# A change to a kernel

A Trainium2 kernel in Tile. Each change is traced through the code before it is run; then its result is given, and at the end why.

## The inputs

From the reference program:

~~~python
kernel_name = 'mk_gnn_resnorm_d1_gnn_r8_3e2c7a'
_drawn_inputs = setup_inputs
def setup_inputs(seed: int=0):
    np.random.seed(seed)
    _w = jnp.asarray
    def _rec_inputs():
        import jax
        import jax.numpy as jnp
        _gk = jax.random.key(seed)
        x = -0.000202 + 1 * jax.random.normal(jax.random.fold_in(_gk, 1), (12500, 128), jnp.float32)
        _s = jax.random.randint(jax.random.fold_in(_gk, 2), (200000,), 0, 12500, jnp.int32)
        _d = jax.random.randint(jax.random.fold_in(_gk, 3), (200000,), 0, 12500, jnp.int32)
        _loop = jnp.arange(12500, dtype=jnp.int32)
        src = jnp.concatenate([_s, _d, _loop])
        dst = jnp.concatenate([_d, _s, _loop])
        _o = jnp.argsort(dst, stable=True)
        src = src[_o]
        dst = dst[_o]
        return (x, src, dst)
    x, src, dst = _rec_inputs()
    def _L0_gnn_setup():
        import jax, jax.numpy as jnp
        import numpy as np
        N_NODES = 6250
        N_EDGES = 100000
        DIM = 128
        ATTN_DIM = 64
        key = jax.random.key(seed)
        ks = jax.random.split(key, 8)
        X = jax.random.normal(ks[0], (N_NODES, DIM), dtype=jnp.float32)
        edge_index = jax.random.randint(ks[1], (2, N_EDGES), 0, N_NODES, dtype=jnp.int64)
        s = 1.0 / np.sqrt(DIM)
        sa = 1.0 / np.sqrt(ATTN_DIM)
        Wq = jax.random.uniform(ks[2], (DIM, ATTN_DIM), jnp.float32, -s, s)
        Wk = jax.random.uniform(ks[3], (DIM, ATTN_DIM), jnp.float32, -s, s)
        Wphi = jax.random.uniform(ks[4], (ATTN_DIM,), jnp.float32, -sa, sa)
        Wy_w = jax.random.uniform(ks[5], (DIM, DIM), jnp.float32, -s, s)
        Wy_b = jax.random.uniform(ks[6], (DIM,), jnp.float32, -s, s)
        We = jax.random.uniform(ks[7], (ATTN_DIM, DIM), jnp.float32, -sa, sa)
        return {'X': X, 'edge_index': edge_index, 'Wq': Wq, 'Wk': Wk, 'Wphi': Wphi, 'Wy_w': Wy_w, 'Wy_b': Wy_b, 'We': We}
    _L0_gnn_all = _L0_gnn_setup()
    _L0_gnn_in = {k: v for k, v in _L0_gnn_all.items() if k in ('Wq', 'Wk', 'Wphi', 'Wy_w', 'Wy_b', 'We')}
    del _L0_gnn_all
    return {'x': x, 'src': src, 'dst': dst, 'L0_gnn_Wq': _L0_gnn_in['Wq'], 'L0_gnn_Wk': _L0_gnn_in['Wk'], 'L0_gnn_Wphi': _L0_gnn_in['Wphi'], 'L0_gnn_Wy_w': _L0_gnn_in['Wy_w'], 'L0_gnn_Wy_b': _L0_gnn_in['Wy_b'], 'L0_gnn_We': _L0_gnn_in['We']}
def setup_inputs(seed=0):
    import zlib
    import numpy as np
    out = dict(_drawn_inputs(seed))
    spreads = {}
    factors = {}
    for name, (base, spread) in spreads.items():
        noise = np.random.default_rng([zlib.crc32(name.encode()), seed]).standard_normal(out[name].shape)
        drawn = base * np.exp(spread * noise) if base else spread * noise
        out[name] = jnp.asarray(drawn.astype(out[name].dtype))
    for name, factor in factors.items():
        out[name] = (out[name] * factor).astype(out[name].dtype)
    return out
~~~

## The kernel

This version passes the check below. Parts that the changes do not touch are left out, as marked.

~~~python
from contextlib import ExitStack
import concourse.bass as bass
import concourse.tile as tile
from concourse import bass_isa, mybir
from concourse.masks import make_identity
from concourse._compat import with_exitstack
F32 = mybir.dt.float32
BF16 = mybir.dt.bfloat16
I32 = mybir.dt.int32
AF = mybir.ActivationFunctionType
ALU = mybir.AluOpType
AX = mybir.AxisListType
PSUM = bass.MemoryType.PSUM
DRAM = bass.MemoryType.DRAM
P = 128
EPS = 1e-5
G = 4
DEEP = 12
TAIL = 9
SOON = 8
COLS = 21
LOOPS = (77, 110)
NCB = 7
ENDS = (4, 2, 1)
FAR = 256.0
NONE = -1.0e30
BEYOND = 1 << 30
CH = 1024
PAD = float.fromhex("0x1.fffffep+0")
KEY0 = 1 << 29
SPLIT = (
    ((0, 128),),
    ((32, 64), (64, 128), (0, 32)),
    ((64, 128), (0, 64)),
    ((96, 128), (0, 96)),
)
N_ACC = 2
GROUP = 6
BODY = 48
CHUNK = 7
def gnn_resnorm(tc, x, src, dst, wq, wk, wphi, wy, wyb, we, out):
    nc = tc.nc
    with tc.tile_pool(name="flag", bufs=1) as fp:
        flag = fp.tile([1, 1], I32, name="flag")
        one_pass(tc, x, src, dst, wq, wk, wphi, wy, wyb, we, out, flag)
        bad = nc.values_load(flag, min_val=0, max_val=1)
        with tc.If(bad > 0):
            general(tc, x, src, dst, wq, wk, wphi, wy, wyb, we, out)
def symmetry(nc, pool, mps, ka, kb, tmp, src, dst, nodes, ident, iota, row, bad):
    E = src.shape[0]
    C = ka.shape[1]
    LC = C.bit_length() - 1
    LP = P.bit_length() - 1
    n = E // P
    rem = E - n * P
    W = n + 1 if rem else n
    assert C == 2**LC and P == 2**LP and W < C and nodes <= 1 << 14
    for t, s in ((ka, src), (kb, dst)):
        i = t.bitcast(I32)
        nc.sync.dma_start(out=i[:, :n], in_=s[0 : n * P].rearrange("(p f) -> p f", p=P))
        if rem:
            nc.vector.memset(i[:, n : n + 1], 0)
            nc.sync.dma_start(out=i[:rem, n : n + 1], in_=s[n * P : E].unsqueeze(1))
    yield
    for c in range(0, W, CH):
        m = min(CH, W - c)
        s, d = ka.bitcast(I32)[:, c : c + m], kb.bitcast(I32)[:, c : c + m]
        lo, hi, eq = tmp[0].bitcast(I32)[:, :m], tmp[1].bitcast(I32)[:, :m], tmp[2][:, :m]
        nc.vector.tensor_tensor(lo, s, d, ALU.min)
        yield
        nc.vector.tensor_tensor(hi, s, d, ALU.max)
        yield
        nc.vector.tensor_tensor(eq, s, d, ALU.is_equal)
        yield
        nc.vector.tensor_tensor(s, s, d, ALU.is_lt)
        yield
        nc.vector.tensor_scalar(lo, lo, 15, KEY0, op0=ALU.logical_shift_left, op1=ALU.bitwise_or)
        yield
        nc.vector.scalar_tensor_tensor(
            lo, hi, 1, lo, op0=ALU.logical_shift_left, op1=ALU.bitwise_or
        )
        yield
        nc.vector.tensor_tensor(lo, lo, s, ALU.bitwise_or)
        yield
        nc.vector.scalar_tensor_tensor(
            ka[:, c : c + m], eq, PAD, tmp[0][:, :m], op0=ALU.mult, op1=ALU.max
        )
        yield
    nc.vector.memset(ka[:, W:], PAD)
    rowi = pool.tile([P, 1], I32, name="rowi")
    nc.vector.tensor_copy(rowi, row)
    biti = pool.tile([P, LP], I32, name="biti")
    for b in range(LP):
        nc.vector.tensor_scalar(
            biti[:, b : b + 1], rowi, b, 1, op0=ALU.logical_shift_right, op1=ALU.bitwise_and
        )
    sgn = pool.tile([P, LP], F32, name="sgn")
    nc.vector.tensor_scalar(sgn, biti, -2.0, 1.0, op0=ALU.mult, op1=ALU.add)
    turn = pool.tile([P, LP + 1], F32, name="turn")
    nc.vector.tensor_copy(turn[:, 0:1], sgn[:, 0:1])
    nc.vector.tensor_copy(turn[:, LP : LP + 1], sgn[:, LP - 1 : LP])
    nc.vector.tensor_tensor(turn[:, 1:LP], sgn[:, 0 : LP - 1], sgn[:, 1:LP], ALU.mult)
    yield
    cur, nxt = ka, kb
    def up(d):
        nonlocal cur, nxt
        i = cur.rearrange("p (c s d) -> p c s d", s=2, d=d)
        o = nxt.rearrange("p (c s d) -> p c s d", s=2, d=d)
        for s, op in enumerate((ALU.min, ALU.max)):
            nc.vector.tensor_tensor(o[:, :, s, :], i[:, :, 0, :], i[:, :, 1, :], op)
            yield
        cur, nxt = nxt, cur
    def both_ways(d, k):
        nonlocal cur, nxt
        pat = "p (b w c s d) -> p b w c s d"
        i = cur.rearrange(pat, w=2, s=2, d=d, c=2**k // (2 * d))
        o = nxt.rearrange(pat, w=2, s=2, d=d, c=2**k // (2 * d))
        for w in range(2):
            for s in range(2):
                op = ALU.max if s != w else ALU.min
                nc.vector.tensor_tensor(
                    o[:, :, w, :, s, :], i[:, :, w, :, 0, :], i[:, :, w, :, 1, :], op
                )
            yield
        cur, nxt = nxt, cur
    def transposed():
        nonlocal cur, nxt
        for c in range(0, C, 4 * P):
            pt = mps.tile([P, 512], F32, name="mps")
            for j in range(4):
                nc.tensor.transpose(
                    pt[:, j * P : (j + 1) * P], cur[:, c + j * P : c + (j + 1) * P], ident
                )
            nc.scalar.copy(nxt[:, c : c + 4 * P], pt)
            yield
        cur, nxt = nxt, cur
    for k in range(1, LC):
        for j in reversed(range(k)):
            yield from both_ways(2**j, k)
    for k in range(LC, LC + LP + 1):
        for c in range(0, C, C // 2):
            v = cur[:, c : c + C // 2]
            nc.scalar.activation(v, v, AF.Copy, scale=turn[:, k - LC : k - LC + 1])
            yield
        if k > LC:
            yield from transposed()
            for j in reversed(range(k - LC)):
                yield from up(2**j)
            yield from transposed()
        for j in reversed(range(LC)):
            yield from up(2**j)
    ki = cur.bitcast(I32)
    nk = C // CH
    follow = pool.tile([P, 1], I32, name="follow")
    nc.sync.dma_start(out=follow[0 : P - 1, :], in_=ki[1:P, 0:1])
    nc.sync.dma_start(out=follow[P - 1 : P, :], in_=ki[P - 1 : P, C - 1 : C])
    one = pool.tile([P, 1], I32, name="one")
    nc.vector.memset(one, 1)
    ups = pool.tile([P, nk], F32, name="ups")
    for c in range(nk):
        t = tmp[0].bitcast(I32)
        nc.vector.tensor_tensor(
            t, ki[:, c * CH : (c + 1) * CH], one.to_broadcast([P, CH]), ALU.bitwise_and
        )
        yield
        nc.vector.tensor_reduce(ups[:, c : c + 1], t, AX.X, ALU.add)
        yield
    tot = pool.tile([P, 1], F32, name="tot")
    nc.vector.tensor_reduce(tot, ups, AX.X, ALU.add)
    nc.vector.tensor_scalar(tot, tot, 2.0, -float(C), op0=ALU.mult, op1=ALU.add)
    lower = pool.tile([P, P], F32, name="lower")
    nc.vector.tensor_scalar(lower, iota, row[:, 0:1], None, op0=ALU.is_gt)
    yield
    pt = mps.tile([P, 512], F32, name="mps")
    nc.tensor.matmul(pt[:, 0:1], lhsT=lower, rhs=tot, start=True, stop=True)
    run = pool.tile([P, nk + 1], F32, name="run")
    nc.vector.tensor_copy(run[:, 0:1], pt[:, 0:1])
    yield
    off = pool.tile([P, nk], F32, name="off")
    for c in range(nk):
        a = c * CH
        di, d1, s = tmp[0].bitcast(I32), tmp[1], tmp[2]
        nc.vector.tensor_tensor(
            di, ki[:, a : a + CH], one.to_broadcast([P, CH]), ALU.bitwise_and
        )
        yield
        nc.vector.tensor_tensor(d1, di, one.to_broadcast([P, CH]), ALU.subtract)
        yield
        nc.vector.tensor_tensor_scan(s, di, d1, run[:, c : c + 1], op0=ALU.add, op1=ALU.add)
        yield
        nc.vector.tensor_copy(run[:, c + 1 : c + 2], s[:, CH - 1 : CH])
        m = CH if c < nk - 1 else CH - 1
        nc.vector.tensor_tensor(
            di[:, :m], ki[:, a : a + m], ki[:, a + 1 : a + 1 + m], ALU.bitwise_xor
        )
        if m < CH:
            nc.vector.tensor_tensor(di[:, m:], ki[:, C - 1 : C], follow, ALU.bitwise_xor)
        yield
        nc.vector.scalar_tensor_tensor(d1, di, 1.5, s, op0=ALU.is_gt, op1=ALU.mult)
        yield
        nc.vector.tensor_reduce(
            off[:, c : c + 1], d1, AX.X, ALU.max, apply_absolute_value=True
        )
        yield
    nc.vector.tensor_reduce(bad, off, AX.X, ALU.max)
    yield
@with_exitstack
def one_pass(ctx, tc, x, src, dst, wq, wk, wphi, wy, wyb, we, out, flag):
    nc = tc.nc
    N, D = x.shape
    A = wq.shape[1]
    E = src.shape[0]
    R = D + A + 1
    PITCH = 256
    NB = -(-N // P)
    NFULL = N // P
    LAST = N - NFULL * P
    NCH = NB // NCB
# ... lines 219 to 224 left out
    SQ = COLS * P
    SHARE = SQ + LOOPS[0]
    FIRST = E - P * SHARE
    NA = -(-FIRST // P)
    rem = FIRST - (NA - 1) * P
    NBA = -(-NA // P)
    NT = NA + P * COLS
    assert NA % P > 1 and LOOPS[1] < P
    def window(first, m):
        y = ((first + m / 2) * N / E - P // 2) / 32 + 0.5
        assert min(y % 1, 1 - y % 1) > 2e-4 or m <= P
        return max(0, min((NB * P - P) // 32, int(y // 1)))
    FULL = P * E / (E - N)
    SHIFT = 0.5
# ... lines 239 to 249 left out
    NG = len(groups)
    const = ctx.enter_context(tc.tile_pool(name="const", bufs=1))
    idxp = ctx.enter_context(tc.tile_pool(name="idxp", bufs=2))
    xp = ctx.enter_context(tc.tile_pool(name="xp", bufs=3))
    nump = ctx.enter_context(tc.tile_pool(name="nump", bufs=2))
    wk1 = ctx.enter_context(tc.tile_pool(name="wk1", bufs=2))
    wk2 = ctx.enter_context(tc.tile_pool(name="wk2", bufs=3))
    qwp = ctx.enter_context(tc.tile_pool(name="qwp", bufs=8))
    qp = ctx.enter_context(tc.tile_pool(name="qp", bufs=8))
    accp = ctx.enter_context(tc.tile_pool(name="accp", bufs=8))
    bps = ctx.enter_context(tc.tile_pool(name="bps", bufs=1, space=PSUM))
    xps = ctx.enter_context(tc.tile_pool(name="xps", bufs=1, space=PSUM))
    qps = ctx.enter_context(tc.tile_pool(name="qps", bufs=1, space=PSUM))
    dps = ctx.enter_context(tc.tile_pool(name="dps", bufs=2, space=PSUM))
    aps = ctx.enter_context(tc.tile_pool(name="aps", bufs=2, space=PSUM))
    mps = ctx.enter_context(tc.tile_pool(name="mps", bufs=1, space=PSUM))
    ctx.enter_context(tc.manual_schedule())
    idx_rows = {}
    def load_idx(b):
# ... lines 269 to 271 left out
        rs = idxp.tile([P, P], I32, name="rs")
        rd = idxp.tile([P, P + 1], I32, name="rd")
        ra = rd[:, 0:P]
        if full < P:
            ra = idxp.tile([P, P], I32, name="ra")
# ... lines 277 to 290 left out
    ident = const.tile([P, P], F32, name="ident")
    make_identity(nc, ident)
    iota = const.tile([P, P], F32, name="iota")
    nc.gpsimd.iota(iota, pattern=[[1, P]], base=0, channel_multiplier=0,
                   allow_small_or_imprecise_dtypes=True)
    row = const.tile([P, 1], F32, name="row")
    nc.gpsimd.iota(row, pattern=[[0, 1]], base=0, channel_multiplier=1,
                   allow_small_or_imprecise_dtypes=True)
    isrc = const.tile([P, (NBA + COLS) * P], I32, name="isrc")
    rows = const.tile([P, (NBA + COLS) * P], BF16, name="rows")
    none = const.tile([P, NBA * P + NT - NA], BF16, name="none")
    NOA = NBA * P
    def place(t):
        if t < NA:
            return t, t % P, t // P, t
        p, c = divmod(t - NA, COLS)
        return NOA + c * P + p, p, NBA + c, NOA + t - NA
    def spread_src(b, f):
        pt = mps.tile([P, 512], F32, name="mps")
        nc.tensor.transpose(pt[:, 0:P], f, ident)
        nc.vector.tensor_copy(isrc[:, b * P : (b + 1) * P], pt[:, 0:P])
    def spread_row(b, r):
        pt = mps.tile([P, 512], F32, name="mps")
        nc.tensor.transpose(pt[:, 0:P], r, ident)
        if b < NBA:
            to = none[:, b * P : (b + 1) * P]
        else:
            to = none[:, NOA:].rearrange("p (t c) -> p t c", c=COLS)[:, :, b - NBA]
        nc.vector.tensor_scalar(to, pt[:, 0:P], 0.0, NONE, op0=ALU.is_equal, op1=ALU.mult)
        nc.scalar.copy(rows[:, b * P : (b + 1) * P], r)
    base = const.tile([P, NBA + COLS], F32, name="base")
    least = const.tile([P, NBA + COLS], F32, name="least")
    most = const.tile([P, NBA + COLS], F32, name="most")
    firsts = const.tile([P, NBA], F32, name="firsts")
    falls = const.tile([P, NBA + 1], F32, name="falls")
    def prep_idx(b):
        rs, rd, ra = idx_rows.pop(b)
        f = idxp.tile([P, P], F32, name="f")
# ... lines 329 to 331 left out
        eq = idxp.tile([P, P], F32, name="eq")
        nc.vector.tensor_tensor(eq, rs, rd[:, 0:P], ALU.is_equal)
        rise = idxp.tile([P, P], F32, name="rise")
# ... lines 335 to 339 left out
        da = idxp.tile([P, P], I32, name="da")
# ... lines 341 to 343 left out
        r = idxp.tile([P, P], F32, name="r")
# ... lines 345 to 352 left out
    def check_idx(b, ra):
        n = min(P, NA - b * P)
        brow = idxp.tile([1, P], F32, name="brow")
# ... lines 356 to 363 left out
        pt = mps.tile([P, 512], F32, name="mps")
# ... lines 365 to 367 left out
        if b == NBA - 1:
            f = idxp.tile([P, P], F32, name="f")
# ... lines 370 to 377 left out
    bufs = [const.tile([P, G, PITCH], F32, name=f"xe{i}") for i in range(DEEP)]
    def gather(g):
        t0, m = groups[g]
        xe = bufs[g % DEEP]
        for j in range(m):
            k = place(t0 + j)[0]
            nc.gpsimd.indirect_dma_start(
                out=xe[:, j, 0:D], out_offset=None, in_=x,
                in_offset=bass.IndirectOffsetOnAxis(ap=isrc[:, k : k + 1], axis=0),
            )
    for g in range(DEEP):
        gather(g)
    ka = const.tile([P, 4 * CH], F32, name="ka")
    kb = const.tile([P, 4 * CH], F32, name="kb")
    tmp = [const.tile([P, CH], F32, name=f"tmp{i}") for i in range(3)]
    wins = const.tile([P, 2 * A + D], F32, name="wins")
    nc.scalar.dma_start(out=wins[:, 0:A], in_=wk)
    nc.scalar.dma_start(out=wins[:, A : 2 * A], in_=wq)
    phi = const.tile([P, A + 1], F32, name="phi")
    nc.scalar.dma_start(out=phi[:, 0:A], in_=wphi.partition_broadcast(P))
    nc.scalar.dma_start(out=wins[:, 2 * A :], in_=wy)
    web = const.tile([A + 1, D], F32, name="web")
# ... lines 400 to 402 left out
    def load_x(c):
# ... lines 404 to 406 left out
        xs[c] = xp.tile([P, NCB, D], F32, name="xs")
# ... lines 408 to 419 left out
    identb = const.tile([P, P], BF16, name="identb")
    nc.vector.tensor_copy(identb, ident)
    other = const.tile([P, P], BF16, name="other")
    nc.vector.tensor_scalar(other, ident, FAR, -FAR, op0=ALU.mult, op1=ALU.add)
    row1 = const.tile([P, 1], F32, name="row1")
    nc.vector.tensor_scalar(row1, row, float(P), None, op0=ALU.add)
    eps = const.tile([P, 1], F32, name="eps")
    nc.vector.memset(eps, EPS)
    ones = const.tile([1, P], F32, name="ones")
# ... lines 429 to 436 left out
    wy_c = const.tile([P, D], F32, name="wy_c")
    web_c = const.tile([A + 1, D], F32, name="web_c")
    def centre():
        mean = const.tile([P, 2], F32, name="mean")
        nc.vector.tensor_reduce(mean[:, 0:1], wy_s, AX.X, ALU.add)
        nc.vector.tensor_reduce(mean[: A + 1, 1:2], web, AX.X, ALU.add)
        nc.vector.tensor_scalar_mul(mean[:, 0:1], mean[:, 0:1], 1.0 / D)
        nc.vector.tensor_scalar_mul(mean[: A + 1, 1:2], mean[: A + 1, 1:2], 1.0 / D)
        nc.vector.tensor_scalar(wy_c, wy_s, mean[:, 0:1], None, op0=ALU.subtract)
        nc.vector.tensor_scalar(web_c, web, mean[: A + 1, 1:2], None, op0=ALU.subtract)
        yield
    scores = const.tile([P, NT], F32, name="scores")
    loops = const.tile([P, NB], F32, name="loops")
    den = const.tile([P, NB], F32, name="den")
    dfl = const.tile([P, NB], F32, name="dfl")
    smax = const.tile([P, 1], F32, name="smax")
# ... lines 453 to 455 left out
    uneven = const.tile([P, 1], F32, name="uneven")
    count = const.tile([P, 1], F32, name="count")
    def squeeze():
# ... lines 459 to 470 left out
        y = wk2.tile([P, COLS], F32, name="y")
        y0 = wk2.tile([P, 1], F32, name="y0")
# ... lines 473 to 478 left out
        yi = wk2.tile([P, COLS], I32, name="yi")
        nc.vector.tensor_copy(yi, y)
        yf = wk2.tile([P, COLS], F32, name="yf")
# ... lines 482 to 493 left out
        fall = wk2.tile([P, -(-SHARE // CH)], F32, name="fall")
# ... lines 495 to 528 left out
        all31 = wk2.tile([P, 1], I32, name="all31")
# ... lines 530 to 549 left out
        for c in range(COLS):
            v = ai[:, c * P : (c + 1) * P]
            si = wk2.tile([P, P], I32, name="si")
            nc.vector.tensor_single_scalar(si, v, 15, op=ALU.logical_shift_right)
            f = wk2.tile([P, P], F32, name="sf")
            nc.vector.tensor_scalar(f, si, float(N - 1), None, op0=ALU.min)
            ri = wk2.tile([P, P], I32, name="ri")
# ... lines 557 to 559 left out
            r = wk2.tile([P, P], F32, name="rf")
# ... lines 561 to 569 left out
    def prep_q(b):
# ... lines 571 to 574 left out
        pt = mps.tile([P, 512], F32, name="mps")
        nc.tensor.transpose(pt[:, 0:P], xb, ident)
        xt = wk2.tile([P, P], F32, name="xt")
        nc.scalar.copy(xt, pt[:, 0:P])
        yield
        pq = mps.tile([P, 512], F32, name="mps")
# ... lines 581 to 583 left out
        q = wk2.tile([P, A], F32, name="q")
        nc.scalar.copy(q, pq[:, 0:A])
        e = wk2.tile([P, A + 1], F32, name="e")
# ... lines 587 to 589 left out
        ep = wk2.tile([P, A + 1], F32, name="epb")
# ... lines 591 to 593 left out
        qs[b] = qp.tile([P, 3, A], BF16, name="qs")
# ... lines 595 to 599 left out
        w = wk2.tile([P, 1], F32, name="w")
        nc.scalar.activation(w, loops[:, b : b + 1], AF.Exp)
        accs[b] = accp.tile([P, R], F32, name="acc")
        nc.scalar.activation(accs[b][:, 0:D], xb, AF.Copy, scale=w[:, 0:1])
        nc.scalar.activation(accs[b][:, D:R], e, AF.Copy, scale=w[:, 0:1])
        sx = wk2.tile([P, 1], F32, name="sx")
        scr = wk2.tile([P, D], F32, name="scr")
# ... lines 607 to 610 left out
    def prep_w(w):
        b, r = divmod(w, 4)
        qw = qwp.tile([P, 3, A], BF16, name="qw")
        nc.sync.dma_start(out=qw[32 * r : P], in_=qs[b][32 * r : P])
        if r:
            nc.sync.dma_start(out=qw[0 : 32 * r], in_=qs[b + 1][0 : 32 * r])
        qws[w] = qw
        qws.pop(w - 8, None)
    st = {}
    def stage1(g):
        ones_of(g)
        xs_of(g)
    def ones_of(g):
        t0, m = groups[g]
        bc = bps.tile([P, G, P], F32, name="bc")
        for j in range(m):
            _, p, b, _ = place(t0 + j)
            nc.tensor.matmul(bc[:, j, :], lhsT=identb[:, p : p + 1].to_broadcast([P, P]),
                             rhs=rows[:, b * P : (b + 1) * P], start=True, stop=True)
        selT = wk1.tile([P, G, P], BF16, name="selT")
        nc.vector.tensor_scalar(
            selT[:, :m, :], bc[:, :m, :], row1[:, 0:1], None, op0=ALU.is_equal
        )
        st["ones", g] = selT
    def xs_of(g):
        t0, m = groups[g]
        xe = bufs[g % DEEP]
        px = xps.tile([P, G, P], F32, name="px")
        for j in range(m):
            nc.tensor.transpose(px[:, j, :], xe[:, j, 0:D], ident)
        xT = wk1.tile([P, G, P], F32, name="xT")
        nc.scalar.copy(xT[:, :m, :], px[:, :m, :])
        st["x", g] = xT
    def stage2(g):
        t0, m = groups[g]
        xe = bufs[g % DEEP]
        selT, xT = st.pop(("ones", g)), st.pop(("x", g))
        qk = qps.tile([P, G, A], F32, name="qk")
        far = dps.tile([P, G, P], F32, name="far")
        for j in range(m):
            nc.tensor.matmul(qk[:, j, :], lhsT=xT[:, j, :], rhs=wk_s, start=True, stop=False)
            for i in range(3):
                nc.tensor.matmul(qk[:, j, :], lhsT=selT[:, j, :], rhs=qws[win[t0 + j]][:, i, :],
                                 start=False, stop=i == 2)
            nc.tensor.matmul(far[:, j, :], lhsT=selT[:, j, :], rhs=other, start=True, stop=True)
        nc.scalar.activation(xe[:, :m, D : D + A], qk[:, :m, :], AF.Tanh)
        st["far", g] = far
    scored = 0
    def stage3(g):
        scores_of(g)
        weights_of(g)
    def scores_of(g):
        nonlocal scored
        t0, m = groups[g]
        xe = bufs[g % DEEP]
        ep = wk1.tile([P, G, A + 1], F32, name="ep")
        for j in range(m):
            nc.vector.scalar_tensor_tensor(
                ep[:, j, :], xe[:, j, D:R], 1.0, phi, op0=ALU.mult, op1=ALU.mult,
                accum_out=scores[:, t0 + j : t0 + j + 1],
            )
        s, k = scores[:, t0 : t0 + m], place(t0)[3]
        for t1, k1 in ((t0, k),) if t0 >= NA or t0 + m <= NA else ((t0, k), (NA, NOA)):
            t2 = min(t0 + m, NA) if t1 < NA else t0 + m
            nc.vector.tensor_tensor(
                scores[:, t1:t2], scores[:, t1:t2], none[:, k1 : k1 + t2 - t1], ALU.add
            )
        scored = t0 + m
    def weights_of(g):
        t0, m = groups[g]
        far = st.pop(("far", g))
        sel = wk1.tile([P, G, P], F32, name="sel")
        for j in range(m):
            nc.scalar.activation(
                sel[:, j, :], far[:, j, :], AF.Exp, bias=scores[:, t0 + j : t0 + j + 1]
            )
        st["sel", g] = sel
    done = []
    cur = {}
    def stage4(g):
        t0, m = groups[g]
        xe = bufs[g % DEEP]
        sel = st.pop(("sel", g))
        for j in range(m):
            t = t0 + j
            w = win[t]
            first = t == 0 or win[t - 1] != w
            last = t == NT - 1 or win[t + 1] != w
            if first:
                cur["u"] = aps.tile([P, 512], F32, name="u")
            u = cur["u"]
            nc.tensor.matmul(u[:, 0:R], lhsT=sel[:, j, :], rhs=xe[:, j, 0:R],
                             start=first, stop=last)
            if last:
                b, r = divmod(w, 4)
                for p0, p1 in SPLIT[r]:
                    a = accs[b + (p1 <= 32 * r)]
                    nc.vector.tensor_tensor(a[p0:p1, :], u[p0:p1, 0:R], a[p0:p1, :], ALU.add)
                nxt = win[t + 1] // 4 if t < NT - 1 else NB
                for b in sorted(accs):
                    if b < nxt:
                        done.append((b, accs.pop(b)))
    nums = {}
    raw = []
    def finish(b, a):
        c, j = divmod(b, NCB)
        if not j:
            nums[c] = nump.tile([P, NCB, D], F32, name="num")
        pt = mps.tile([P, 512], F32, name="mps")
        nc.tensor.transpose(pt[:, 0:P], a[:, 0:D], ident)
        nc.tensor.transpose(pt[: A + 1, P : 2 * P], a[:, D:R], ident)
        ut = wk2.tile([P, P], F32, name="ut")
        et = wk2.tile([A + 1, P], F32, name="et")
        copy = nc.scalar.copy if b < NB - 1 else nc.vector.tensor_copy
        copy(ut, pt[:, 0:P])
        copy(et, pt[: A + 1, P : 2 * P])
        copy(den[:, b : b + 1], a[:, R - 1 : R])
        yield
        pn = mps.tile([P, 512], F32, name="mps")
        nc.tensor.matmul(pn[:, 0:D], lhsT=ut, rhs=wy_c, start=True, stop=False)
        nc.tensor.matmul(pn[:, 0:D], lhsT=et, rhs=web_c, start=False, stop=True)
        if b < NB - 1:
            nc.scalar.copy(nums[c][:, j, :], pn[:, 0:D])
        else:
            raw.append(pn[:, 0:D])
        if b + 1 in norms and b + 1 < NB - ENDS[-1]:
            rest.append(norm(norms[b + 1], b + 1))
    seen = seen_q = 0
    def floor_of(pt=None, pf=None):
        nonlocal seen, seen_q
        t1, b1 = scored, ready_q
        most_of = []
        if t1 > seen:
            most_of.append((P, scores[:, seen:t1]))
        if min(b1, NFULL) > seen_q:
            most_of.append((P, loops[:, seen_q : min(b1, NFULL)]))
        if b1 == NB > seen_q:
            most_of.append((LAST, loops[:LAST, NFULL:NB]))
        seen, seen_q = t1, b1
        for n, v in most_of:
            top = wk2.tile([P, 1], F32, name="top")
            nc.vector.tensor_reduce(top[:n], v, AX.X, ALU.max)
            nc.vector.tensor_tensor(smax[:n], smax[:n], top[:n], ALU.max)
        pt = pt or mps.tile([P, 512], F32, name="mps")
        nc.tensor.transpose(pt[:1, 0:P], smax, ident)
        m1 = wk2.tile([1, 1], F32, name="m1")
        nc.vector.tensor_reduce(m1, pt[:1, 0:P], AX.X, ALU.max)
        yield
        pf = pf or mps.tile([P, 512], F32, name="mps")
        nc.tensor.matmul(pf[:, 0:1], lhsT=ones, rhs=m1, start=True, stop=True)
        floor = wk2.tile([P, 1], F32, name="floor")
        nc.scalar.activation(floor, pf[:, 0:1], AF.Exp)
        nc.vector.tensor_scalar_mul(floor, floor, 1e-9)
        yield
        return floor
    def norm(b0, b1, floor=None, after=None):
        n = b1 - b0
        c, j = divmod(b0, NCB)
        num, xc = nums[c][:, j : j + n, :], xs[c][:, j : j + n, :]
        floor = floor or (yield from floor_of())
        nc.vector.tensor_scalar(dfl[:, b0:b1], den[:, b0:b1], floor[:, 0:1], None, op0=ALU.add)
        rden = wk1.tile([P, NCB], F32, name="rden")
        nc.vector.reciprocal(rden[:, :n], dfl[:, b0:b1])
        var = wk1.tile([P, NCB], F32, name="var")
        for j in range(n):
            nc.vector.scalar_tensor_tensor(
                num[:, j, :], raw[0] if raw and b1 == NB else num[:, j, :],
                rden[:, j : j + 1], xc[:, j, :],
                op0=ALU.mult, op1=ALU.add,
            )
            scr = wk2.tile([P, D], F32, name="scr")
            nc.scalar.activation(scr, num[:, j, :], AF.Square, accum_out=var[:, j : j + 1])
            if j % 2:
                yield
        rstd = wk1.tile([P, NCB], F32, name="rstd")
        nc.scalar.activation(rstd[:, :n], var[:, :n], AF.Sqrt, bias=eps[:, 0:1], scale=1.0 / D)
        yield
        nc.vector.reciprocal(rstd[:, :n], rstd[:, :n])
        for j in range(n):
            if after:
                nc.vector.tensor_scalar_mul(num[:, j, :], num[:, j, :], rstd[:, j : j + 1])
                after()
            else:
                nc.scalar.activation(
                    num[:, j, :], num[:, j, :], AF.Copy, scale=rstd[:, j : j + 1]
                )
            if j % 3 == 2:
                yield
        b2 = min(b1, NFULL)
        if b2 > b0:
            nc.sync.dma_start(
                out=out[b0 * P : b2 * P, :].rearrange("(c p) d -> p c d", p=P),
                in_=num[:, : b2 - b0, :],
            )
        if b1 > NFULL:
            nc.sync.dma_start(out=out[NFULL * P : N, :], in_=num[:LAST, NFULL - b0, :])
        if b1 == c * NCB + NCB:
            del xs[c], nums[c]
    bad = const.tile([P, 7], F32, name="bad")
    square = const.tile([P, P], F32, name="square")
    def checks():
        nc.vector.memset(square, 1.0)
        nc.vector.tensor_tensor(least, base, least, ALU.is_gt)
        nc.vector.tensor_reduce(bad[:, 1:2], least, AX.X, ALU.max)
        nc.vector.tensor_tensor(most, most, base, ALU.subtract)
        nc.vector.tensor_single_scalar(most, most, P - 0.5, op=ALU.is_gt)
        yield
        nc.vector.tensor_reduce(bad[:, 2:3], most, AX.X, ALU.max)
        c = wk2.tile([P, 3], F32, name="c")
        nc.vector.tensor_scalar(c[:, 0:1], count, -float(LOOPS[0]), None, op0=ALU.add)
        nc.vector.tensor_scalar(c[:, 1:2], count, -float(LOOPS[1]), None, op0=ALU.add)
        nc.vector.tensor_tensor(bad[:, 3:4], c[:, 0:1], c[:, 1:2], ALU.mult)
        nc.vector.tensor_copy(bad[:, 4:5], uneven)
        nc.vector.tensor_reduce(c[:, 2:3], firsts, AX.X, ALU.add)
        nc.vector.tensor_tensor(c[:, 2:3], c[:, 2:3], count, ALU.add)
        yield
        pt = mps.tile([P, 512], F32, name="mps")
        nc.tensor.matmul(pt[:, 0:1], lhsT=square, rhs=c[:, 2:3], start=True, stop=True)
        nc.vector.tensor_single_scalar(bad[:, 5:6], pt[:, 0:1], float(N), op=ALU.not_equal)
        nc.vector.tensor_reduce(c[:, 2:3], falls, AX.X, ALU.min)
        nc.vector.tensor_scalar_mul(bad[:, 6:7], c[:, 2:3], -1.0)
        yield
    prep = []
    ends = []
    rest = []
    next_q = next_w = ready_q = 0
    def step(*queues):
        for tasks in queues:
            while tasks:
                try:
                    next(tasks[0])
                    return True
                except StopIteration:
                    tasks.pop(0)
        return False
    def block(b):
        nonlocal ready_q
        yield from prep_q(b)
        ready_q = b + 1
    def windows(w):
        prep_w(w)
        yield from ()
    def ask(g):
        nonlocal next_q, next_w
        wl = win[sum(groups[min(g, NG - 1)]) - 1]
        while next_w <= wl:
            while next_q < min(NB, next_w // 4 + 2):
                prep.append(block(next_q))
                next_q += 1
            prep.append(windows(next_w))
            next_w += 1
    later = [squeeze(),
             symmetry(nc, const, mps, ka, kb, tmp, src, dst, N, ident, iota, row, uneven),
             checks()]
    prep.append(first)
    ask(1)
    while step(prep):
        pass
    prep += [prep_idx(b) for b in range(1, NBA)] + [centre()]
    ask(SOON)
    def more():
        for b in done:
            ends.append(finish(*b))
        done.clear()
    at_sort = None
    for g in range(NG - TAIL):
        if g >= 2:
            stage3(g - 2)
        stage1(g)
        if g >= 3:
            stage4(g - 3)
        if g >= 1:
            stage2(g - 1)
        h = g - 3 + DEEP
        if DEEP <= h < NG:
            while sum(groups[h]) > NA and not squeezed:
                step(later)
            gather(h)
        ask(g + SOON)
        while win[sum(groups[g + 1]) - 1] not in qws:
            step(prep)
        more()
        step(prep, ends, rest)
        if not squeezed:
            step(later)
            if g % 3 == 0:
                step(later)
        else:
            at_sort = at_sort or g
            if (g - at_sort) * 8 // 9 != (g - at_sort - 1) * 8 // 9:
                step(later)
        if g % 4 == 0:
            step(prep, ends, rest)
    while step(ends, rest, later):
        pass
    g = NG - TAIL
    stage3(g - 2)
    stage4(g - 3)
    stage2(g - 1)
    scores_of(g - 1)
    ones_of(g)
    for h in range(g - 3 + DEEP, NG):
        gather(h)
    for g in range(NG - TAIL, NG):
        ask(g)
        while win[sum(groups[g]) - 1] not in qws:
            step(prep)
        xs_of(g)
        weights_of(g - 1)
        stage4(g - 2)
        more()
        stage2(g)
        if g + 1 < NG:
            ones_of(g + 1)
        scores_of(g)
        step(ends)
        step(ends)
    last_floor = []
    worst = const.tile([1, 1], F32, name="worst")
    def verdict():
        nc.vector.tensor_scalar(den, den, last_floor[0][:, 0:1], None, op0=ALU.add)
        nc.vector.tensor_tensor(den, den, dfl, ALU.not_equal)
        nc.vector.tensor_reduce(bad[:, 0:1], den, AX.X, ALU.max)
        badm = wk2.tile([P, 1], F32, name="badm")
        nc.vector.tensor_reduce(badm, bad, AX.X, ALU.max)
        pt = mps.tile([P, 512], F32, name="mps")
        nc.tensor.transpose(pt[:1, 0:P], badm, ident)
        nc.vector.tensor_reduce(worst, pt[:1, 0:P], AX.X, ALU.max)
        nc.vector.tensor_single_scalar(flag, worst, 0.0, op=ALU.is_gt)
    pt, pf = (p.tile([P, G, P], F32, name=n)[:, 0, :] for p, n in ((xps, "px"), (bps, "bc")))
    def at_last():
        last_floor.append((yield from floor_of(pt, pf)))
        nc.scalar.activation(wk2.tile([P, 1], F32, name="top"), eps, AF.Sqrt)
    floors = at_last()
    stage4(NG - 2)
    weights_of(NG - 1)
    next(floors)
    stage4(NG - 1)
    more()
    for _ in floors:
        pass
    b1 = NB - ENDS[-1]
    early = norm(b1 - ENDS[-2], b1, last_floor[0])
    step(ends)
    next(early)
    while step(ends):
        pass
    next(early)
    late = norm(b1, NB, last_floor[0], verdict)
    next(late)
    for norms_left in (early, late):
        for _ in norms_left:
            pass
@with_exitstack
def general(ctx, tc, x, src, dst, wq, wk, wphi, wy, wyb, we, out):
    nc = tc.nc
    N, D = x.shape
    A = wq.shape[1]
    E = src.shape[0]
    R = D + 1 + A
    NB = -(-N // P)
    NFULL = N // P
    LAST = N - NFULL * P
    NPAD = NB * P
    NROWS = NPAD + P
    NCHUNK = NB // CHUNK
    assert NB % CHUNK == 0 and NFULL == NB - 1
    const = ctx.enter_context(tc.tile_pool(name="const", bufs=1))
    dram = ctx.enter_context(tc.tile_pool(name="dram", bufs=1, space=DRAM))
    kv_tab = dram.tile([NPAD, R], F32, name="kv_tab")
    q_tab = dram.tile([NPAD, A], F32, name="q_tab")
    accs = [dram.tile([NROWS, R], F32, name=f"acc{i}") for i in range(N_ACC)]
    xs = const.tile([P, NB, D], F32, name="xs")
    nc.vector.memset(xs[:, NFULL, :], 0.0)
    for c in range(NCHUNK):
        b0, b1 = c * CHUNK, min((c + 1) * CHUNK, NFULL)
        nc.sync.dma_start(
            out=xs[:, b0:b1, :], in_=x[b0 * P : b1 * P, :].rearrange("(c p) d -> p c d", p=P)
        )
    nc.sync.dma_start(out=xs[:LAST, NFULL, :], in_=x[NFULL * P : N, :])
    wall = const.tile([P, D + 2 * A], F32, name="wall")
    nc.scalar.dma_start(out=wall[:, 0:D], in_=wy)
    nc.scalar.dma_start(out=wall[:, D : D + A], in_=wk)
    nc.scalar.dma_start(out=wall[:, D + A : D + 2 * A], in_=wq)
    bias = const.tile([P, D], F32, name="bias")
    nc.scalar.dma_start(out=bias, in_=wyb.partition_broadcast(P))
    phi = const.tile([P, A], F32, name="phi")
    nc.scalar.dma_start(out=phi, in_=wphi.partition_broadcast(P))
    we_sb = const.tile([A, D], F32, name="we_sb")
    nc.scalar.dma_start(out=we_sb, in_=we)
    ident = const.tile([P, P], F32, name="ident")
    make_identity(nc, ident)
    before = const.tile([P, P], F32, name="before")
    nc.gpsimd.memset(before, 1.0)
    nc.gpsimd.affine_select(
        out=before, in_=before, compare_op=ALU.is_gt, fill=0.0, base=0,
        pattern=[[-1, P]], channel_multiplier=1,
    )
    spare = const.tile([P, 1], F32, name="spare")
    nc.gpsimd.iota(
        spare, pattern=[[0, 1]], base=NPAD, channel_multiplier=1,
        allow_small_or_imprecise_dtypes=True,
    )
    eps = const.tile([P, 1], F32, name="eps")
    nc.vector.memset(eps, EPS)
    nshift = const.tile([P, 1], F32, name="nshift")
    nc.vector.tensor_reduce(nshift, phi, AX.X, ALU.add, apply_absolute_value=True)
    nc.vector.tensor_scalar(nshift, nshift, -64.0, 0.0, op0=ALU.add, op1=ALU.max)
    nc.vector.tensor_scalar_mul(nshift, nshift, -1.0)
    smax = const.tile([P, 1], F32, name="smax")
    nc.vector.memset(smax, -3.0e38)
    per = NROWS * R // P
    part = per // 9
    assert per * P == NROWS * R and part * 9 == per
    with tc.tile_pool(name="zero", bufs=1) as zp:
        zero = zp.tile([P, part], F32, name="zero")
        nc.gpsimd.memset(zero, 0.0)
        for acc in accs:
            flat = acc.rearrange("n r -> (n r)").rearrange("(p f) -> p f", p=P)
            for i in range(9):
                nc.scalar.dma_start(out=flat[:, i * part : (i + 1) * part], in_=zero)
        with tc.tile_pool(name="prj", bufs=2) as pp, tc.tile_pool(
            name="prj_t", bufs=3
        ) as tp, tc.tile_pool(name="prj_ps", bufs=3, space=PSUM) as ps:
            for c in range(NCHUNK):
                kvs = pp.tile([P, CHUNK, R], F32, name="kvs")
                qs = pp.tile([P, CHUNK, A], F32, name="qs")
                nc.gpsimd.memset(kvs[:, :, D : D + 1], 1.0)
                for j in range(CHUNK):
                    pt = ps.tile([P, P], F32, name="pt")
                    nc.tensor.transpose(pt, xs[:, c * CHUNK + j, :], ident)
                    xt = tp.tile([P, P], F32, name="xt")
                    nc.vector.tensor_copy(xt, pt)
                    po = ps.tile([P, D + 2 * A], F32, name="po")
                    nc.tensor.matmul(po, lhsT=xt, rhs=wall, start=True, stop=True)
                    nc.vector.tensor_tensor(kvs[:, j, 0:D], po[:, 0:D], bias, ALU.add)
                    nc.scalar.copy(kvs[:, j, D + 1 : R], po[:, D : D + A])
                    nc.scalar.copy(qs[:, j, :], po[:, D + A : D + 2 * A])
                rows = slice(c * CHUNK * P, (c + 1) * CHUNK * P)
                nc.sync.dma_start(
                    out=kv_tab[rows, :].rearrange("(c p) r -> p c r", p=P), in_=kvs
                )
                nc.sync.dma_start(
                    out=q_tab[rows, :].rearrange("(c p) a -> p c a", p=P), in_=qs
                )
    with tc.tile_pool(name="idx", bufs=2) as ip, tc.tile_pool(
        name="rows", bufs=4
    ) as rp, tc.tile_pool(name="wrk", bufs=3) as wp, tc.tile_pool(
        name="sel_ps", bufs=3, space=PSUM
    ) as sps, tc.tile_pool(name="sum_ps", bufs=3, space=PSUM) as ups:
        def edges(first, nt, n):
            ld = "(p t) -> p t"
            isrc = ip.tile([P, BODY], I32, name="isrc")
            idst = ip.tile([P, BODY], I32, name="idst")
            nc.sync.dma_start(
                out=isrc[:n, :nt], in_=src[bass.ds(first, n * nt)].rearrange(ld, p=n)
            )
            nc.sync.dma_start(
                out=idst[:n, :nt], in_=dst[bass.ds(first, n * nt)].rearrange(ld, p=n)
            )
            fsrc = ip.tile([P, BODY], F32, name="fsrc")
            nc.vector.tensor_copy(fsrc[:n, :nt], isrc[:n, :nt])
            scores = ip.tile([P, BODY], F32, name="scores")
            groups = [(g, min(GROUP, nt - g)) for g in range(0, nt, GROUP)]
            def gather(g, m):
                kv = rp.tile([P, GROUP, R], F32, name="kv")
                q = rp.tile([P, GROUP, A], F32, name="q")
                for j in range(m):
                    t = g + j
                    nc.gpsimd.indirect_dma_start(
                        out=kv[:n, j, :], out_offset=None, in_=kv_tab,
                        in_offset=bass.IndirectOffsetOnAxis(ap=idst[:n, t : t + 1], axis=0),
                    )
                    nc.gpsimd.indirect_dma_start(
                        out=q[:n, j, :], out_offset=None, in_=q_tab,
                        in_offset=bass.IndirectOffsetOnAxis(ap=isrc[:n, t : t + 1], axis=0),
                    )
                return kv, q
            def compute(g, m, kv, q):
                sels = []
                for j0 in range(0, m, 2):
                    srow = sps.tile([P, 2, P], F32, name="srow")
                    for j in range(j0, min(j0 + 2, m)):
                        nc.tensor.transpose(
                            srow[:n, j - j0, :n],
                            fsrc[:n, g + j : g + j + 1].to_broadcast([n, n]),
                            ident[:n, :n],
                        )
                    sels.append(srow)
                seen = wp.tile([P, GROUP], F32, name="seen")
                for j in range(m):
                    scr = wp.tile([P, P], F32, name="scr")
                    nc.vector.scalar_tensor_tensor(
                        scr[:n, :n], sels[j // 2][:n, j % 2, :n], fsrc[:n, g + j : g + j + 1],
                        before[:n, :n], op0=ALU.is_equal, op1=ALU.mult,
                        accum_out=seen[:n, j : j + 1],
                    )
                off = wp.tile([P, GROUP], F32, name="off")
                nc.vector.tensor_scalar(
                    off[:n, :m], fsrc[:n, g : g + m], spare[:n, 0:1], -1.0,
                    op0=ALU.subtract, op1=ALU.mult,
                )
                mov = wp.tile([P, GROUP], F32, name="mov")
                nc.vector.scalar_tensor_tensor(
                    mov[:n, :m], seen[:n, :m], 0.5, off[:n, :m], op0=ALU.is_gt, op1=ALU.mult
                )
                to = wp.tile([P, GROUP], I32, name="to")
                nc.vector.tensor_tensor(to[:n, :m], mov[:n, :m], fsrc[:n, g : g + m], ALU.add)
                e = kv[:n, :m, D + 1 : R]
                nc.vector.tensor_tensor(e, e, q[:n, :m, :], ALU.add)
                nc.scalar.activation(e, e, AF.Tanh)
                we_ = wp.tile([P, GROUP, A], F32, name="we_")
                nc.vector.tensor_tensor(
                    we_[:n, :m, :], e, phi[:n].unsqueeze(1).to_broadcast([n, m, A]), ALU.mult
                )
                nc.vector.tensor_reduce(scores[:n, g : g + m], we_[:n, :m, :], AX.X, ALU.add)
                w = wp.tile([P, GROUP], F32, name="w")
                nc.scalar.activation(
                    w[:n, :m], scores[:n, g : g + m], AF.Exp, bias=nshift[:n, 0:1]
                )
                for j0 in range(0, m, 2):
                    k = min(2, m - j0)
                    pu = ups.tile([P, 2, R], F32, name="pu")
                    for j in range(j0, j0 + k):
                        sel = wp.tile([P, P], F32, name="sel")
                        nc.vector.tensor_scalar(
                            sel[:n, :n], sels[j // 2][:n, j % 2, :n],
                            fsrc[:n, g + j : g + j + 1], w[:n, j : j + 1],
# ... lines 1139 to 1144 left out
                    su = wp.tile([P, 2, R], F32, name="su", bufs=6)
                    nc.scalar.copy(su[:n, :k, :], pu[:n, :k, :])
                    for j in range(j0, j0 + k):
# ... lines 1148 to 1153 left out
                        )
            ahead = [gather(*groups[0])]
            for i, (g, m) in enumerate(groups):
                if i + 1 < len(groups):
                    ahead.append(gather(*groups[i + 1]))
                compute(g, m, *ahead.pop(0))
            most = wp.tile([P, 1], F32, name="most")
# ... lines 1161 to 1172 left out
    floor = const.tile([P, 1], F32, name="floor")
# ... lines 1174 to 1176 left out
    with tc.tile_pool(name="fin", bufs=2) as fp, tc.tile_pool(
        name="fin_t", bufs=3
    ) as tp, tc.tile_pool(name="fin_ps", bufs=3, space=PSUM) as ps:
        for c in range(NCHUNK):
            rows = slice(c * CHUNK * P, (c + 1) * CHUNK * P)
            parts = []
            for a, acc in enumerate(accs):
                s = fp.tile([P, CHUNK, R], F32, name=f"s{a}")
# ... lines 1185 to 1191 left out
            rden = fp.tile([P, CHUNK], F32, name="rden")
            nc.vector.tensor_scalar(rden, s[:, :, D], floor[:, 0:1], None, op0=ALU.add)
            nc.vector.reciprocal(rden, rden)
            y = fp.tile([P, CHUNK, D], F32, name="y")
            mv = fp.tile([P, CHUNK, 2], F32, name="mv")
            for j in range(CHUNK):
                pt = ps.tile([A, P], F32, name="pt")
                nc.tensor.transpose(pt, s[:, j, D + 1 : R], ident)
                et = tp.tile([A, P], F32, name="et")
                nc.scalar.copy(et, pt)
                po = ps.tile([P, D], F32, name="po")
# ... lines 1203 to 1208 left out
                st = tp.tile([P, 6], F32, name="st")
                nc.vector.bn_stats(st, y[:, j, :])
                nc.vector.bn_aggr(mv[:, j, :], st)
            rstd = fp.tile([P, CHUNK], F32, name="rstd")
# ... lines 1213 to 1226 left out
_INS = ['x', 'src', 'dst', 'L0_gnn_Wq', 'L0_gnn_Wk', 'L0_gnn_Wphi', 'L0_gnn_Wy_w', 'L0_gnn_Wy_b', 'L0_gnn_We']
_OUTS = [((12500, 128), 'float32')]
def kernel(**inputs):
# ... lines 1230 to 1236 left out
    for name in _INS:
        a = _np.ascontiguousarray(inputs[name])
        arrays[f"in_{name}_dram"] = a
        args.append(nc.dram_tensor(f"in_{name}_dram", a.shape, _mybir.dt.from_np(a.dtype), kind="ExternalInput").ap())
    for i, (shape, dtype) in enumerate(_OUTS):
        dt = _mybir.dt.from_np(_np.dtype(dtype))
        args.append(nc.dram_tensor(f"out_{i}_dram", shape, dt, kind="ExternalOutput").ap())
    with _tile.TileContext(nc) as tc:
        gnn_resnorm(tc, *args)
    r = _run(nc, [arrays], core_ids=[0])
    got = tuple(r.results[0][f"out_{i}_dram"] for i in range(len(_OUTS)))
    return got[0]
~~~

## The check

Each version is built for the chip and then run in the instruction-level simulator with its race detector on. The run must end, and the outputs must be finite and agree with the reference within bounds. A version can fail by a data race, a semaphore race, a deadlock, NaN or inf, wrong values, a read of memory that it has not written, or a refusal by the build. The simulator fills memory that was never written with NaN and refuses most reads of bytes that still belong to an earlier tile. Tile gives a tile its slot at its first write; tiles of one tag take their slots in the order in which the code first writes them, while other ready work may be reordered; a deadlock over slots is found when the kernel is built.

## Change 1, to the kernel above

~~~diff
--- before.py
+++ after.py
@@ -16,7 +16,7 @@
 EPS = 1e-5
 G = 4
 DEEP = 12
-TAIL = 9
+TAIL = 11
 SOON = 8
 COLS = 21
 LOOPS = (77, 110)
@@ -901,16 +901,18 @@
                 step(later)
         if g % 4 == 0:
             step(prep, ends, rest)
+    print("left", len(later), len(rest), len(ends), len(prep))
+    n = 0
     while step(ends, rest, later):
-        pass
+        n += 1
+    print(n)
     g = NG - TAIL
     stage3(g - 2)
     stage4(g - 3)
     stage2(g - 1)
     scores_of(g - 1)
     ones_of(g)
-    for h in range(g - 3 + DEEP, NG):
-        gather(h)
+    gather(g - 3 + DEEP)
     for g in range(NG - TAIL, NG):
         ask(g)
         while win[sum(groups[g]) - 1] not in qws:
@@ -919,12 +921,15 @@
         weights_of(g - 1)
         stage4(g - 2)
         more()
+        if g - 2 + DEEP < NG:
+            gather(g - 2 + DEEP)
         stage2(g)
         if g + 1 < NG:
             ones_of(g + 1)
         scores_of(g)
-        step(ends)
-        step(ends)
+        if g < NG - 3:
+            step(prep, ends)
+            step(prep, ends)
     last_floor = []
     worst = const.tile([1, 1], F32, name="worst")
     def verdict():
~~~

### Trace

1. The hunks in order.
- `TAIL = 11`: the main loop `range(NG - TAIL)` ends two trips earlier and the tail gains two. Touches the `bufs[g % DEEP]` indices, the drain point of `ends, rest, later`, tags `far`, `sel`, `selT`, `xT`, `u`.
- Two `print` calls and a counter `n`: Python at build time, no instruction.
- The loop of gathers before the tail becomes one `gather(g - 3 + DEEP)`: `bufs`, `isrc`.
- In the tail, `gather(g - 2 + DEEP)` after `stage4(g - 2)`: `bufs`, `isrc`.
- `step(ends)` twice becomes `step(prep, ends)` twice, only for `g < NG - 3`: `mps`, `acc`, `qs`, `qw`, `num`, `xs`, `raw`.

2. Sizes. E = 412500, SHARE = 21·128 + 77 = 2765, FIRST = 412500 − 353920 = 58580, NA = 458, NT = 458 + 2688 = 3146, NB = 98, NFULL = 97, LAST = 84. With G = 4, NG is about 787; `groups`, `win` and `norms` are built in lines left out. A group holds at most 512 edges without loops, and a node has about 32 of those, so a group advances about 16 nodes, a window of 32 nodes lasts about two groups, a block of 128 about eight. A tail of 11 full groups would cover about 176 nodes.

3. Is every group gathered once? The prologue gathers 0 to 11. The main loop gathers `h = g - 3 + DEEP` = g + 9 from h = 12; its last trip g = NG−12 gives h = NG−3. Before the tail, g = NG−11 gives `gather(NG-2)`. The first tail trip g = NG−11 has g − 2 + 12 = NG−1 < NG, so `gather(NG-1)`. The trip g = NG−10 gives NG and the condition fails. All groups are covered, and no index reaches NG.

4. Does a gather overwrite a buffer before its last reader? `gather(NG-2)` writes `xe[:, j, 0:D]` of the buffer of group NG−14. That group's last reader is `stage4(g - 3)` = `stage4(NG-14)`, traced four lines above. `gather(NG-1)` reuses the buffer of NG−13 and follows `stage4(g - 2)` = `stage4(NG-13)` on the same trip. Both follow their readers in trace order, so Tile derives the write-after-read wait from the tile's access history. `xs_of(NG-2)` and `xs_of(NG-1)` are traced nine and ten trips later. The columns `D:R` are not written by the gather.

5. Are the indices written? `place(t0 + j)[0]` points into the squeezed part of `isrc`. The main loop holds `while sum(groups[h]) > NA and not squeezed: step(later)`, met near group 114, and `while step(ends, rest, later)` empties `later` before either new gather. Neighbours on the GpSimd queue are only other gathers, into different buffers.

6. Pipeline keys at the hand-over, g = NG−11. The last main trip did `stage3(NG-14)`, `stage1(NG-12)`, `stage4(NG-15)`, `stage2(NG-13)`. Then `stage3(NG-13)`, `stage4(NG-14)`, `stage2(NG-12)`, `scores_of(NG-12)`, `ones_of(NG-11)`. Every `st.pop` finds its key. Live `far` tiles are at most two against `dps` bufs 2; `sel` NG−13 is read by `stage4(g - 2)` right after `sel` NG−12 is written, two against `wk1` bufs 2. The window for `stage2(NG-12)` was waited for at trip NG−13 through `groups[g + 1]`.

7. Does the earlier drain leave `prep` work that collides on the single `mps` bank? The last main `ask(g + SOON)` is now `ask(NG-4)`; the drain omits `prep`. Blocks are asked up to `next_w // 4 + 2`, so block 97 is asked once window 384 is, nodes near 12288 to 12416, about groups NG−9 to NG−13, before NG−4. `prep_q` writes `pt`, copies it to `xt`, then yields; `finish` copies `pt` to `ut` and `et`, then yields. Neither printed part holds an unread `mps` tile across a yield. Parts of the rest of `prep_q` are left out. The main loop interleaves them by `step(prep, ends, rest)`, and the new call keeps that priority without `rest`.

8. Windows in the tail. `while win[...] not in qws: step(prep)` still precedes `stage2(g)`. Early stepping runs `prep_w` at most to the window of NG−4, which at trip NG−11 is seven groups or about four windows ahead. `qws.pop(w - 8, None)` drops only a window eight behind, and `qwp` has 8 slots. The window in use survives.

9. Which finishes become pending in the tail? `stage4` releases blocks `b < win[t+1] // 4`. The last window is at most (12544 − 128)/32 = 388; the last tile is centred near node 12498, start near 12434, y ≈ 388.6 + 0.5, clamped to 388, block 97. 52-text Block 95 is released at window 384, centre about 12336, 164 nodes from the end, with full groups about group NG−10. Block 94 leaves, with full groups, near NG−18, and the drain empties it.

10. Does block 95 finish in time? `stage4(NG-10)` runs at trip NG−8, and trips up to NG−4 give two steps each, about ten steps. `finish` needs two. Competing `prep` work is at most what remains of block 97 and a few windows; a window has `yield from ()`, so one `step` runs through it and continues into `ends`. There is room. `finish(95)` appends to `rest` only when 96 is in `norms`; `early = norm(95, 97, ...)` covers 95 and 96, so a norm boundary at 96 is not expected. The boundary at 95 comes from `finish(94)`, which the drain handles together with `rest`.

11. Does block 96 finish before `early` reads it? `next(early)` reads `den[:, 95:97]` and `nums[13][:, 4:6, :]`. If block 96 is released by `stage4(g-2)` in trips NG−2 or NG−1, or by the final `stage4(NG - 2)`, no tail step touches it now. After `more()`, `ends` is [finish(96), finish(97)]. The single `step(ends)` runs the first half of finish(96), which writes `den[:, 96]` and yields before `nums[c][:, j, :]` is written. `next(early)` would then read `num[:, 1, :]` unwritten: the loop yields only at `j % 2`, after j = 1.

12. Step 11 tested against the passing code. There, that single `step(ends)` precedes `next(early)`, so block 96 was complete by the end of the tail, hence released by `stage4` of group NG−3 or earlier, at trip NG−1 or earlier. The new code steps last at trip NG−4, which sees releases up to `stage4(NG-6)`. The release occurs at the tile before the first with window 388, needing y ≥ 388: centre ≥ 387.5·32 + 64 = 12464, 36 nodes from the end, about nine tiles at four nodes each, so group NG−3 with full groups. With smaller end groups the index moves earlier, but NG−6 needs those nine tiles to span five groups. The exact `win` is left out. On the printed figures the release falls at trip NG−1, after stepping has stopped.

13. Following it through: `nums[13]` exists from block 91, but column j = 96 − 91 = 5 has no writer traced before `scalar_tensor_tensor` reads it; `raw` is empty and b1 ≠ NB. `nums[13]` takes a slot of `nump` with bufs 2, last used by `nums[11]`. The bytes of column 5 still belong to that earlier tile, a read the simulator refuses. `del xs[c], nums[c]` needs b1 = 98, so no Python error comes first.

14. Weighing. The gathers, windows and slots close. The guard `g < NG - 3` leaves finish(96) queued, and `early` reads its `num` column before the copy from `pn`, on every schedule. The doubt lies in the left-out `groups` and `win`. The forecast is a refused read of another tile's bytes in `norm`.

Verdict before the run: it reads memory that it has not written, or goes out of bounds (chance of passing: 22 in 100).

### Result

The version read memory that it had not written, or went out of bounds.

~~~text
RuntimeError: Attempt to read data for sbuf tensor num_56759 (id: 4798) accessed memory that's potentially conflicting with
  - num_48322 (line 718, id: 4098)
~~~

## Trying a fix

Steps 11 to 13 found it. The read of num_56759 (id 4798) is likely `early` taking block 96's unfilled column; num_48322 (id 4098, line 718) is likely the older `num` tile in that slot. Everything ahead of block 97 must leave `ends` before `next(early)`.

~~~diff
--- before.py
+++ after.py
@@ -958,4 +958,6 @@
     early = norm(b1 - ENDS[-2], b1, last_floor[0])
     step(ends)
+    while len(ends) > 1:
+        step(ends)
     next(early)
     while step(ends):
~~~

With finish(96) and finish(97) queued, the first `step` does half of 96; the next completes it, pops it and starts 97, so the loop stops with both columns written. The single `mps` slot is safe: each `pt` is copied out before its yield, and `raw` is still made after `next(early)`. A further fault would have to come from left-out `groups` or `norms`, which seems unlikely. Chance of passing: 90 in 100.

The patched version passed the check.

The run confirms that finishing block 96 before `next(early)` removes the refused read. It does not show at which trip block 96 is queued, which depends on the left-out `groups` and `win`, and the patched version was not run on a chip. The patch cures the fault. Every line of the change stays, but work on block 96 left over by the tail is now traced in one run before `early`.

## Why change 1 failed

The rule comes from the code. `finish` yields after `copy(den[:, b : b + 1], ...)` and writes `nc.scalar.copy(nums[c][:, j, :], pn[:, 0:D])` only on its next step, so that step must be traced before `norm` reads the column. Before the change, two `step(ends)` on every tail trip supplied it.

By the code a chip would be harmed (not run): `var` comes from stale data, the late copy overwrites column 5 with the undivided sum, and rows 12288 to 12415 are stored wrong.

The trace in hindsight. Steps 11 to 13 decided it, by the real cause. Step 7 miscounts: "12288 to 12416, about groups NG−9 to NG−13"; 12416 is 84 nodes from the end, with full groups about NG−5, and window 384 is first used by tiles centred near node 12336, with full groups about NG−10. Step 11 lists "trips NG−2 or NG−1", but trip NG−3 is unstepped too. Steps 2, 9, 10 and 12 rested on the left-out `groups`, `win` and `norms`; steps 5 and 7 on `squeeze` and `prep_q`. The runs bear out that finish(96) was incomplete. The gathers of steps 3 and 4 stand in the patched version, which passed.

To carry over. When a change removes or guards calls that advance queued generators, list what is still queued at the end and count the steps each task needs to reach each write that later code reads. Compare that with the steps traced before the first reader of that write.
